# A change to a kernel

A Trainium2 kernel in raw Bass. Each change is traced through the code before it is run; then its result is given, and at the end why.

## The inputs

From the reference program:

~~~python
kernel_name = 'mk_macaron_d4_jaxref_r8_46a4c3'
~~~

The reference program's inputs, by name, type and shape:

~~~text
L0_attn_x: float32 [2, 1024, 128]
L0_attn_log_A: float32 [128]
L0_attn_B_w: float32 [128, 128]
L0_attn_B_b: float32 [128]
L0_attn_C_w: float32 [128, 128]
L0_attn_C_b: float32 [128]
L0_ffn_cn_w1: float32 [128, 128]
L0_ffn_cn_b1: float32 [128]
L0_ffn_cn_w2: float32 [128, 64]
L0_ffn_cn_b2: float32 [64]
L0_ffn_cn_w3: float32 [64, 32]
L0_ffn_cn_b3: float32 [32]
L0_ffn_cn_w4: float32 [32, 1]
L0_ffn_cn_b4: float32 [1]
L0_ffn_gc_w1: float32 [128, 64]
L0_ffn_gc_b1: float32 [64]
L0_ffn_gc_w2: float32 [64, 32]
L0_ffn_gc_b2: float32 [32]
L0_ffn_gc_w3: float32 [32, 1]
L0_ffn_gc_b3: float32 [1]
L0_ffn_adaptive_range: float32 [1]
L1_attn_Wq: float32 [128, 128]
L1_attn_bq: float32 [128]
L1_attn_Wk: float32 [128, 128]
L1_attn_bk: float32 [128]
L1_attn_Wv: float32 [128, 128]
L1_attn_bv: float32 [128]
L1_attn_Wo: float32 [128, 128]
L1_attn_bo: float32 [128]
L1_ffn_router_w: float32 [128, 8]
L1_ffn_up_w: float32 [7, 128, 512]
L1_ffn_gate_w: float32 [7, 128, 512]
L1_ffn_down_w: float32 [7, 512, 128]
L1_ffn_shared_up_w: float32 [128, 512]
L1_ffn_shared_gate_w: float32 [128, 512]
L1_ffn_shared_down_w: float32 [512, 128]
L2_attn_norm_w: float32 [128]
L2_attn_norm_b: float32 [128]
L2_attn_qkv_w: float32 [384, 128]
L2_attn_qkv_b: float32 [384]
L2_attn_proj_w: float32 [128, 128]
L2_attn_proj_b: float32 [128]
L2_ffn_w1_w: float32 [512, 128]
L2_ffn_w1_s: float32 [512]
L2_ffn_w2_w: float32 [512, 128]
L2_ffn_w2_s: float32 [512]
L2_ffn_h1_w: float32 [512, 512]
L2_ffn_h1_s: float32 [512]
L2_ffn_h2_w: float32 [512, 512]
L2_ffn_h2_s: float32 [512]
L2_ffn_w3_w: float32 [128, 512]
L2_ffn_w3_s: float32 [128]
L3_attn_norm1_w: float32 [128]
L3_attn_norm2_w: float32 [128]
L3_attn_g_wq: float32 [128, 128]
L3_attn_g_kv_down: float32 [128, 32]
L3_attn_g_k_up: float32 [32, 32]
L3_attn_g_v_up: float32 [32, 32]
L3_attn_g_wo: float32 [128, 128]
L3_attn_l_wq: float32 [128, 128]
L3_attn_l_wk: float32 [128, 32]
L3_attn_l_wv: float32 [128, 32]
L3_attn_l_wo: float32 [128, 128]
L3_ffn_Wg: float32 [128, 32]
L3_ffn_W1: float32 [32, 128, 64]
L3_ffn_W2: float32 [32, 64, 128]
L3_ffn_W3: float32 [32, 128, 64]
L3_ffn_Ws1: float32 [128, 128]
L3_ffn_Ws2: float32 [128, 128]
L3_ffn_Ws3: float32 [128, 128]
~~~

## The kernel

This version passes the check below. Parts that the changes do not touch are left out, as marked.

~~~python
from contextlib import ExitStack
import numpy as np
import concourse.bass as bass
from concourse import mybir
ALU = mybir.AluOpType
ACT = mybir.ActivationFunctionType
AX = mybir.AxisListType
F32 = mybir.dt.float32
BF16 = mybir.dt.bfloat16
U16 = mybir.dt.uint16
I32 = mybir.dt.int32
P = 128
D = 128
NB, T = 2, 1024
N = NB * T
NT = N // P
CH = 512
NC = N // CH
TPC = CH // P
LN_EPS = 1e-5
# ... lines 21 to 40 left out
CONST_COLS, CONST_W = columns([("ident", 128), ("twist", 128), ("first8", 8), ("earlier", 128), ("ones", 128), ("block_start", NT + 8)])
class Steps:
    def __init__(self, eng, sem):
        self.eng, self.sem, self.n = eng, sem, 0
    def did(self, ins):
        ins.then_inc(self.sem, 1)
        self.n += 1
        return self.n
    def after(self, n):
        self.eng.wait_ge(self.sem, n)
    def chain(self, ins):
        self.after(self.did(ins))
class Core:
    def __init__(self, nc, ctx):
        self.nc, self.ctx = nc, ctx
        self.stage_sems = []
        self.x = self.sb(ctx, "x", [P, NT, D])
        self.xn = self.sb(ctx, "xn", [P, NT, D])
        self.xnT = self.sb(ctx, "xnT", [P, N])
        self.stats = self.sb(ctx, "stats", [P, NT, 6])
        self.meanvar = self.sb(ctx, "meanvar", [P, NT, 2])
        self.rstd = self.sb(ctx, "rstd", [P, NT])
        self.zero = self.sb(ctx, "zero", [P, D])
        self.mhalf = self.sb(ctx, "mhalf", [P, NT])
        self.const = self.sb(ctx, "const", [P, CONST_W])
        self.psum = ctx.enter_context(nc.psum_tensor("psum", [P, 8, CH], F32))
    def sb(self, ctx, name, shape, dt=F32):
        return ctx.enter_context(self.nc.sbuf_tensor(name, shape, dt))
    def weight_sem(self, ctx, name):
        s = ctx.enter_context(self.nc.semaphore(name))
        self.first_stage_sem = s.num + 1
        return s
    def sem(self, ctx, name):
        s = self.nc.alloc_semaphore(name, num=self.first_stage_sem + len(self.stage_sems))
        self.stage_sems.append(s)
        return s
    def block(self, ctx):
        sems, self.stage_sems = self.stage_sems, []
        def close():
            self.nc.all_engine_barrier(sems_to_clear=range(sems[0].num, sems[-1].num + 1))
            for s in sems:
                self.nc.release_semaphore(s)
        ctx.callback(close)
        return ctx.enter_context(self.nc.Block())
    def c(self, name):
        a, w = CONST_COLS[name]
# ... lines 87 to 94 stand in the diff
        self.stat_step = core.sem(ctx, tag + "stat_step")
        self.xn_ready = core.sem(ctx, tag + "xn_ready")
        self.turned = core.sem(ctx, tag + "turned")
        self.xnT_ready = core.sem(ctx, tag + "xnT_ready")
    def vector(self, v):
# ... lines 100 to 105 stand in the diff
                v.wait_ge(self.stat_step, t + 1)
                ins = v.bn_aggr(k.meanvar[:, t, :], k.stats[:, t, :])
                ins.then_inc(self.var_ready, 1)
        def normalise(c):
            v.wait_ge(self.var_ready, TPC * (c + 1))
            v.wait_ge(self.rstd_ready, c + 1)
            for t in range(TPC * c, TPC * (c + 1)):
                v.tensor_scalar(k.xn[:, t, :], k.x[:, t, :], k.meanvar[:, t, 0:1], k.rstd[:, t:t + 1],
# ... lines 114 to 119 left out
    def pool(self, g):
        k = self.k
        for c in range(NC):
# ... lines 123 to 126 left out
            g.tensor_tensor(k.rstd[:, a:b], k.rstd[:, a:b], k.mhalf[:, a:b], ALU.pow).then_inc(self.rstd_ready, 1)
    def tensor(self, pe, c):
        k = self.k
        if c >= 2:
            pe.wait_ge(self.xnT_ready, c - 1)
        for t in range(TPC):
            pe.wait_ge(self.xn_ready, TPC * c + t + 1)
            ins = pe.transpose(k.psum[:, self.BANKS[c % 2], t * P:(t + 1) * P], k.xn[:, TPC * c + t, :], k.c("ident"))
        ins.then_inc(self.turned, 1)
    def scalar(self, act, c):
# ... lines 137 to 187 stand in the diff
        ctx_pe = core.sem(ctx, tag + "ctx_pe")
# ... lines 189 to 232 stand in the diff
                v.wait_ge(back, c + 1)
                xs = core.x[:, TPC * c:TPC * (c + 1), :].rearrange("p t d -> p (t d)")
                s.did(v.scalar_tensor_tensor(xs, core.psum[:, 4 + c, :], 0.5, xs, ALU.mult, ALU.add))
        @block.tensor
        def _(pe):
# ... lines 238 to 251 stand in the diff
                            pe.wait_ge(ctx_act, layer - 1)
                            pe.wait_ge(hid_ready, (layer - 2) * NC + 1)
                        pe.matmul(core.psum[0:ctx_cols, 4 * ((layer + 1) % 2), 0:NB], w(ctx_name, ctx_rows), ctx_in[:, :], start=True, stop=True).then_inc(ctx_pe, 1)
                        pe.wait_ge(ctx_act, layer)
                    for c in range(NC):
# ... lines 257 to 279 stand in the diff
                    ins = act.activation(g1[:, :], core.psum[0:64, 0, 0:NB], ACT.Gelu, bias=w("gc_b1", 64), scale=SUMS)
                elif layer == 1:
                    ins = act.activation(g2[:, :], core.psum[0:32, 4, 0:NB], ACT.Gelu, bias=w("gc_b2", 32))
                else:
# ... lines 284 to 313 stand in the diff
    def w(name, rows=P):
        a, n = L0_COLS[name]
        return w0[0:rows, a:a + n]
    with ExitStack() as ctx:
        ln = LayerNorm(core, ctx, tag)
        decay = core.sb(ctx, tag + "decay", [P, 1])
        decays = core.sb(ctx, tag + "decays", [P, CH])
# ... lines 321 to 329 left out
        block = core.block(ctx)
        @block.gpsimd
        def _(g):
            ln.pool(g)
        @block.scalar
        def _(act):
            act.activation(decay[:, :], w("log_A"), ACT.Sigmoid).then_inc(decay_ready, 1)
            for c in range(NC):
                ln.scalar(act, c)
                act.wait_ge(bx_pe, c + 1)
                act.activation(bx[:, c, :], core.psum[:, c, :], ACT.Identity, bias=w("B_b")).then_inc(bx_ready, 1)
        @block.tensor
        def _(pe):
# ... lines 343 to 348 left out
            for c in range(NC):
                ln.tensor(pe, c)
                pe.wait_ge(ln.xnT_ready, c + 1)
# ... lines 352 to 357 left out
        def _(v):
# ... lines 359 to 363 left out
            for c in range(NC):
# ... lines 365 to 367 left out
                first = h[:, c * CH - 1:c * CH] if c % CPB else 0.0
                v.tensor_tensor_scan(h[:, c * CH:(c + 1) * CH], decays[:, :], bx[:, c, :], first, ALU.mult, ALU.add).then_inc(h_ready, 1)
# ... lines 370 to 375 left out
def top1_stage(core, w1, w1_in, dram_experts, sorted_x, sorted_y, cleared, scattered, gathered, call, tag):
    nc = core.nc
    E, HT = 8, 4
# ... lines 379 to 381 left out
    HALF = NC // 2
# ... lines 383 to 387 left out
    with ExitStack() as ctx:
        ln = LayerNorm(core, ctx, tag)
        logit = core.sb(ctx, tag + "logit", [P, NT, E])
        prob = core.sb(ctx, tag + "prob", [P, NT, E])
        first = core.sb(ctx, tag + "first", [P, NT, E])
# ... lines 393 to 408 left out
        rows = [core.sb(ctx, f"{tag}rows{odd}", [P, D]) for odd in range(2)]
# ... lines 410 to 438 left out
        block = core.block(ctx)
        def reach(eng, sem, count):
            if not isinstance(count, int) or count > 0:
                eng.wait_ge(sem, count)
# ... lines 443 to 451 left out
        def _(sp):
# ... lines 453 to 457 left out
            def load(pair, odd):
                reach(sp, turn_pe, pair * 2 + odd - 1)
                src = blocks_x[:, bass.ds(pair * 2 + odd, 1), :].rearrange("p o d -> p (o d)")
                sp.dma_start(rows[odd][:, :], src).then_inc(rows_in[odd], 16)
# ... lines 462 to 475 left out
        def _(g):
            ln.pool(g)
            g.wait_ge(cleared, 16)
            g.wait_ge(place_ready, 2)
            g.wait_ge(ln.xn_ready, NT)
            for t in range(NT):
                to = bass.IndirectOffsetOnAxis(ap=place_in[:, t:t + 1], axis=0)
                g.indirect_dma_start(sorted_x, to, core.xn[:, t, :], None).then_inc(scattered, 16)
            g.wait_ge(spilled, 16 * (BLOCKS // 2))
            for t in range(NT):
                at = bass.IndirectOffsetOnAxis(ap=place_out[:, t:t + 1], axis=0)
                g.indirect_dma_start(routed[:, t, :], None, sorted_y, at).then_inc(gathered[t], 16)
        @block.scalar
        def _(act):
# ... lines 490 to 493 left out
            def gate(n, odd):
# ... lines 495 to 511 left out
        def _(pe):
            pe.wait_ge(w1_in, 16)
            def logits(c):
                pe.wait_ge(ln.xnT_ready, c + 1)
# ... lines 516 to 539 left out
            def turn(pair, odd):
                pe.wait_ge(rows_in[odd], pair * 16 + 16)
                reach(pe, rowsT_ready, pair * 2 + odd)
                pe.transpose(core.psum[:, TURN, 0:P], rows[odd][:, :], core.c("ident")).then_inc(turn_pe, 1)
# ... lines 544 to 591 left out
        def _(v):
# ... lines 593 to 604 left out
            v.tensor_tensor(chosen[:, :, :].rearrange("p e t -> p t e"), first[:, :, :], wide(most[:, :]), ALU.is_equal).then_inc(chosen_ready, 1)
# ... lines 606 to 673 left out
            v.wait_ge(out_read, DOWN1 + HALF)
            for t in range(HALF * HT - 1, NT):
                add_routed(t)
def mlp_stage(core, w2, w2_in, tag):
    nc = core.nc
    HT = 4
    def w(name, j=0):
        a, n = L2_COLS[name]
        return w2[:, a + j * P:a + (j + 1) * P] if n > HT else w2[:, a + j:a + j + 1]
    with ExitStack() as ctx:
        ln = LayerNorm(core, ctx, tag)
        gate = core.sb(ctx, tag + "gate", [P, 2, CH])
# ... lines 686 to 698 left out
        block = core.block(ctx)
# ... lines 700 to 702 left out
        def _(g):
            ln.pool(g)
        @block.scalar
        def _(act):
            act.wait_ge(w2_in, 16)
            for c in range(NC):
                ln.scalar(act, c)
                for j in range(HT):
# ... lines 711 to 714 left out
                    act.activation(gate[:, n % 2, :], core.psum[:, GATE[n % 2], :], ACT.Silu, scale=w("s1", j)).then_inc(silu_ready, 1)
            act.sem_inc(gelu_ready, 1)
            with act.Fori(0, NC) as c:
                for layer, dst, scale in ((0, h1, "sh1"), (1, h2, "sh2")):
                    for j in range(HT):
                        n = layer * HT + j
                        act.wait_ge(hid_pe, c * GELUS + n + 1)
                        act.activation(dst[:, j, :], core.psum[:, HID[n % 2], :], ACT.Gelu, scale=w(scale, j)).then_inc(gelu_ready, 1)
        @block.tensor
        def _(pe):
            pe.wait_ge(w2_in, 16)
            ln.tensor(pe, 0)
            for c in range(NC):
                if c + 1 < NC:
                    ln.tensor(pe, c + 1)
                pe.wait_ge(ln.xnT_ready, c + 1)
# ... lines 731 to 758 left out
        def _(v):
# ... lines 760 to 768 left out
            v.sem_inc(added, 1)
# ... lines 770 to 778 left out
class Norm:
    BANKS = (6, 7)
    def __init__(self, core, ctx, tag, src, dst, rms=False, eps=LN_EPS):
        self.k, self.src, self.dst, self.rms, self.eps = core, src, dst, rms, eps
        self.square = core.sb(ctx, tag + "square", [P, NT])
        self.stat_step = core.sem(ctx, tag + "stat_step")
        self.var_ready = core.sem(ctx, tag + "var_ready")
        self.pool_step = core.sem(ctx, tag + "pool_step")
        self.rstd_ready = core.sem(ctx, tag + "rstd_ready")
        self.xn_ready = core.sem(ctx, tag + "xn_ready")
        self.turned = core.sem(ctx, tag + "turned")
        self.xnT_ready = core.sem(ctx, tag + "xnT_ready")
# ... lines 791 to 814 left out
    def pool(self, g):
        k = self.k
        s = Steps(g, self.pool_step)
        for c in range(NC):
# ... lines 819 to 826 left out
            g.tensor_tensor(r, r, k.mhalf[:, a:b], ALU.pow).then_inc(self.rstd_ready, 1)
    def tensor(self, pe, c):
        k = self.k
        if c >= 2:
            pe.wait_ge(self.xnT_ready, c - 1)
        for t in range(TPC):
            pe.wait_ge(self.xn_ready, TPC * c + t + 1)
            ins = pe.transpose(k.psum[:, self.BANKS[c % 2], t * P:(t + 1) * P], self.dst[:, TPC * c + t, :], k.c("ident"))
        ins.then_inc(self.turned, 1)
    def scalar(self, act, c, gain=1.0, bias=0.0):
        k = self.k
        act.wait_ge(self.turned, c + 1)
        act.activation(k.xnT[:, c * CH:(c + 1) * CH], k.psum[:, self.BANKS[c % 2], :], ACT.Identity, bias=bias, scale=gain).then_inc(self.xnT_ready, 1)
def norm_stage(core, tag):
    with ExitStack() as ctx:
        ln = Norm(core, ctx, tag, core.x, core.xn)
        block = core.block(ctx)
        @block.gpsimd
        def _(g):
            ln.pool(g)
        @block.vector
        def _(v):
            ln.vector(v)
class Split:
    PARTS = 3
    def __init__(self, core, ctx, tag, rows, scratch):
        self.k, self.rows, self.scratch = core, rows, scratch
        self.parts = [core.sb(ctx, f"{tag}parts{i}", [r, self.PARTS, 2, CH], BF16) for i, r in enumerate(rows)]
        self.rest = [core.sb(ctx, f"{tag}rest{i}", [r, CH]) for i, r in enumerate(rows)]
        self.heads_pe = core.sem(ctx, tag + "heads_pe")
        self.part_ready = core.sem(ctx, tag + "part_ready")
        self.rest_ready = core.sem(ctx, tag + "rest_ready")
        self.spilled = [[core.sem(ctx, f"{tag}spilled{i}{odd}") for odd in range(2)] for i in range(2)]
# ... lines 860 to 863 left out
    def scalar(self, act, c, sources):
        for p in range(self.PARTS):
            for i, source in enumerate(sources):
                if p == 0:
                    act.wait_ge(self.heads_pe, 2 * c + i + 1)
                    if c >= 2:
                        act.wait_ge(self.spilled[i][c % 2], 16 * (c // 2))
                else:
                    act.wait_ge(self.rest_ready, self.left(c, p, i))
                    source = self.rest[i][:, :]
                act.activation(self.parts[i][:, p, c % 2, :], source, ACT.Copy).then_inc(self.part_ready, 1)
    def vector(self, v, c, sources):
        for p in range(1, self.PARTS):
            for i, source in enumerate(sources):
                v.wait_ge(self.part_ready, self.parted(c, p - 1, i))
                if p > 1:
                    v.wait_ge(self.rest_ready, self.left(c, p - 1, i))
                elif c:
                    v.wait_ge(self.rest_ready, self.left(c - 1, self.PARTS - 1, i))
                v.tensor_tensor(self.rest[i][:, :], source if p == 1 else self.rest[i][:, :], self.parts[i][:, p - 1, c % 2, :],
                                ALU.subtract).then_inc(self.rest_ready, 1)
# ... lines 885 to 896 left out
HEADS, HD = 16, 8
GROUP = 4
def rope_project_stage(core, w3, w3_in, v_all, scratch, tag):
    nc = core.nc
    QK = 2 * 2 * D
    def w(name, rows=P):
        a, n = L1_COLS[name]
        return w3[0:rows, a:a + n]
    with ExitStack() as ctx:
        ln = LayerNorm(core, ctx, tag)
# ... lines 907 to 916 left out
        block = core.block(ctx)
# ... lines 918 to 921 left out
        def _(g):
            ln.pool(g)
        @block.sync
        def _(sp):
            for c in range(NC):
                for i in range(2):
                    sp_.sync(sp, c, i)
            sp_.landed(sp)
        @block.tensor
        def _(pe):
# ... lines 932 to 934 left out
            def turn(t):
# ... lines 936 to 938 left out
                elif t == TPC:
                    pe.wait_ge(ln.xnT_ready, NC)
# ... lines 941 to 947 left out
            for t in range(NT):
                pe.wait_ge(ln.xnT_ready, t // TPC + 1)
# ... lines 950 to 959 left out
        def _(act):
            act.wait_ge(w3_in, 16)
            for c in range(NC):
                ln.scalar(act, c)
            for c in range(NC):
                sp_.scalar(act, c, [turned_bank(c, i) for i in range(2)])
# ... lines 966 to 1014 left out
def attend_causal_stage(core, masks, masks_in, v_all, scratch, kv_heads, ones, w_out, w_out_in, b_out, out, tag):
    nc = core.nc
    guard = ones is not None
    PARTS = Split.PARTS
# ... lines 1019 to 1026 left out
    SLOTS = 2 if guard else 3
    O_BANK = (6, 7)
    MAX_BANK = (4, 5)
# ... lines 1030 to 1056 left out
    with ExitStack() as ctx:
# ... lines 1058 to 1091 left out
        block = core.block(ctx)
# ... lines 1093 to 1101 left out
        def copy_o(eng, n, half):
            eng.wait_ge(pv_pe, n * BLOCKS + LAST_OF_HALF[half] + 1)
            if n:
                eng.wait_ge(o_turned, 2 * (n - 1) + half + 1)
# ... lines 1106 to 1112 left out
        def _(sp):
            def load(n):
# ... lines 1115 to 1117 left out
                for i in range(PARTS):
                    q = scratch[0][i].rearrange("b r t -> (b r) t")[n * (G * HD):(n + 1) * (G * HD), :].rearrange("(d h) t -> d (h t)", h=G)
                    sp.dma_start(at(qs, i), q.unsqueeze(0).broadcast_to([PARTS, HD, G * T])).then_inc(stack_in[slot], 16)
# ... lines 1121 to 1142 left out
        def _(g):
            s = Steps(g, set_up)
            s.chain(g.memset(vslot[:, :, :, :, :], 0.0))
            s.chain(g.memset(vslot[:, :, :, :, HD:HD + 1], 1.0))
            for n in range(GROUPS):
                if n >= 2:
                    g.wait_ge(pv_pe, (n - 1) * BLOCKS)
                a = n % GPB * VH * HD
                src = v_all[:, n // GPB * KT:(n // GPB + 1) * KT, a:a + VH * HD].rearrange("p k (h d) -> p k h d", d=HD)
                g.tensor_copy(vslot[:, n % 2, :, :, 0:HD], src).then_inc(vslot_ready, 1)
        @block.tensor
        def _(pe):
            pe.wait_ge(masks_in, 16)
            def max_unit(n, u):
# ... lines 1157 to 1164 left out
                bank = core.psum[:, MAX_BANK[count % 2], :]
# ... lines 1166 to 1177 left out
            def scores(n, u):
# ... lines 1179 to 1190 left out
                for hh in range(h0, h0 + heads):
                    bank, off = place(hh, heads, wide, count % SLOTS)
# ... lines 1193 to 1270 left out
        def _(act):
# ... lines 1272 to 1286 left out
            if guard:
                dst = ks[ROWS:KROWS, :, :, :].rearrange("r s h t -> r (s h) t").bitcast(U16)
                act.dma_start(dst, ones.unsqueeze(1).broadcast_to([PARTS, RING * VH, T])).then_inc(ones_in, 16)
# ... lines 1290 to 1303 left out
        def _(v):
            def max_unit(n, u):
# ... lines 1306 to 1311 left out
                v.tensor_reduce(most[:, h0:h0 + heads, at], src, AX.X, ALU.max).then_inc(max_read, 1)
# ... lines 1313 to 1329 left out
            def mask_probs(n, b):
                v.wait_ge(probs_ready, n * UNITS + first_unit[b + 1])
                part = probs[:, (n * BLOCKS + b) % PROBS, :, 0:P]
                v.tensor_tensor(part, part, keep[:, :].unsqueeze(1).broadcast_to([P, G, P]), ALU.mult).then_inc(masked, 1)
            def normalise(n, half):
# ... lines 1335 to 1342 left out
                v.tensor_tensor(dst, turned[:, :, :, 0:HD], sums[:, :, :].unsqueeze(3).broadcast_to([P, KPH, G, HD]), ALU.mult).then_inc(o_ready, 1)
# ... lines 1344 to 1381 left out
def attend_band_stage(core, masks, masks_in, v_all, scratch, window, w_out, w_out_in, out, also, tag):
    nc = core.nc
    PARTS = Split.PARTS
# ... lines 1385 to 1390 left out
    SLOTS = 3
# ... lines 1392 to 1395 left out
    with ExitStack() as ctx:
# ... lines 1397 to 1421 left out
        block = core.block(ctx)
# ... lines 1423 to 1425 left out
        def _(sp):
            def load(n):
                batch, head, slot = n // GPB, n % GPB, n % RING
                for i in range(PARTS):
                    rows = slice(i * PARTS * HD, (i + 1) * PARTS * HD)
                    q = scratch[0][i].rearrange("b r t -> (b r) t")[n * (G * HD):(n + 1) * (G * HD), :].rearrange("(d h) t -> d (h t)", h=G)
                    sp.dma_start(qs[rows, slot, :, :].rearrange("r h t -> r (h t)"), q.unsqueeze(0).broadcast_to([PARTS, HD, G * T])).then_inc(stack_in[slot], 16)
                    k = scratch[1].rearrange("p b (g d h) t -> p d (b g) (h t)", d=HD, h=G)[:, :, batch, head * T:(head + 1) * T]
                    sp.dma_start(ks[rows, slot, :], k).then_inc(stack_in[slot], 16)
            for n in range(GROUPS):
                if n >= RING:
                    sp.wait_ge(score_pe, (n - RING + 1) * KT)
                load(n)
        @block.gpsimd
        def _(g):
            s = Steps(g, set_up)
            s.chain(g.memset(vslot[:, :, :, :], 0.0))
            s.chain(g.memset(vslot[:, :, :, HD:HD + 1], 1.0))
            for n in range(GROUPS):
                if n >= 2:
                    g.wait_ge(pv_pe, (n - 1) * KT)
                a = n % GPB * HD
                g.tensor_copy(vslot[:, n % 2, :, 0:HD], v_all[:, n // GPB * KT:(n // GPB + 1) * KT, a:a + HD]).then_inc(vslot_ready, 1)
# ... lines 1449 to 1515 left out
        def _(act):
# ... lines 1517 to 1521 left out
            for n in range(GROUPS):
                for kt in range(KT):
# ... lines 1524 to 1527 left out
                    wide, bank = width(kt), 2 * (count % SLOTS)
                    src = core.psum[:, bank:bank + 2, 0:2 * WIDE].rearrange("p b (h q) -> p b h q", q=WIDE)[:, :, :, 0:wide]
                    dst = probs[:, count % PROBS, :, 0:wide].rearrange("p (b h) q -> p b h q", b=2)
                    act.activation(dst, src, ACT.Exp, scale=SCALE).then_inc(probs_ready, 1)
# ... lines 1532 to 1540 left out
        def _(v):
            def normalise(n, half):
# ... lines 1543 to 1550 left out
                v.tensor_tensor(dst, turned[:, :, :, 0:HD], sums[:, :, :].unsqueeze(3).broadcast_to([P, KPH, G, HD]), ALU.mult).then_inc(o_ready, 1)
# ... lines 1552 to 1558 left out
            for n in range(GROUPS):
                for kt in range(KT):
# ... lines 1561 to 1563 left out
                    v.tensor_tensor(part, part, keep[:, 0:wide].unsqueeze(1).broadcast_to([P, G, wide]), ALU.mult).then_inc(masked, 1)
# ... lines 1565 to 1575 left out
def channels_stage(core, w4, w4_in, tag):
# ... lines 1577 to 1580 left out
    def w(name, rows=P):
        a, n = L2A_COLS[name]
        return w4[0:rows, a:a + n]
    with ExitStack() as ctx:
        xr = core.sb(ctx, tag + "xr", [P, NT, D])
        ln = Norm(core, ctx, tag, core.xn, xr)
# ... lines 1587 to 1605 left out
        block = core.block(ctx)
        @block.gpsimd
        def _(g):
            ln.pool(g)
        @block.tensor
        def _(pe):
# ... lines 1612 to 1618 left out
            for c in range(NC):
                if c + 1 < NC:
                    ln.tensor(pe, c + 1)
                pe.wait_ge(ln.xnT_ready, c + 1)
# ... lines 1623 to 1647 left out
        def _(act):
            act.wait_ge(w4_in, 16)
            for c in range(NC):
                ln.scalar(act, c, gain=w("norm_w"), bias=w("norm_b"))
                act.wait_ge(v_pe, c + 1)
                act.activation(vT[:, c * CH:(c + 1) * CH], core.psum[:, 2 + c % 2, :], ACT.Identity, bias=w("v_b")).then_inc(v_ready, 1)
# ... lines 1654 to 1687 left out
def top4_stage(core, w5, w5_in, masks, select, select_in, dram_experts, tag):
    nc = core.nc
    E, TOP, CAPACITY = 32, 4, 4 * N * 4 // 32
    PAIRS = E // 2
    SLOTS = 2
    STEPS = SLOTS * NC
    PARTS = 3
# ... lines 1695 to 1698 left out
    with ExitStack() as ctx:
        ln = LayerNorm(core, ctx, tag)
# ... lines 1701 to 1716 left out
        prod = core.sb(ctx, tag + "prod", [P, 2, CH])
# ... lines 1718 to 1735 left out
        prod_ready = core.sem(ctx, tag + "prod_ready")
        hid_ready = core.sem(ctx, tag + "hid_ready")
        down_pe = core.sem(ctx, tag + "down_pe")
        block = core.block(ctx)
        @block.gpsimd
        def _(g):
            g.memset(inside[:, :, :], 1.0).then_inc(set_up, 1)
            g.memset(inside_t[:, :, :], 1.0).then_inc(set_up, 1)
            g.wait_ge(set_up, 2)
            g.memset(inside[:, :, 0:1], 0.0).then_inc(set_up, 1)
            g.memset(inside_t[:, :, 0:1], 0.0).then_inc(set_up, 1)
            g.memset(split[:, :, PARTS:P // E, :], 0.0).then_inc(set_up, 1)
            ln.pool(g)
        @block.sync
        def _(sp):
            for s in range(SLOTS):
                sp.sem_inc(slot_free[s], 1)
            sp.dma_start(slot[SLOTS][:, :, :], dram_experts[PAIRS]).then_inc(slot_in[SLOTS], 16)
            with sp.Fori(0, PAIRS // SLOTS) as i:
                for s in range(SLOTS):
                    sp.wait_ge(slot_free[s], i + 1)
                    sp.dma_start(slot[s][:, :, :], dram_experts[bass.ds(i * SLOTS + s, 1), :, :, :].rearrange("e p j d -> (e p) j d")).then_inc(slot_in[s], 16)
        @block.scalar
        def _(act):
# ... lines 1760 to 1763 left out
            def silus(n, buf, bank):
                act.wait_ge(gate_pe, n + 1)
                act.activation(silu[:, buf, :], core.psum[:, bank, :], ACT.Silu).then_inc(silu_ready, 1)
# ... lines 1767 to 1773 left out
            with act.Fori(0, PAIRS // SLOTS) as i:
                for k in range(STEPS):
                    n = i * STEPS + NC + k
                    act.wait_ge(prod_ready, i * STEPS + NC + k - 1)
                    silus(n, k % 2, G_BANK)
        @block.tensor
        def _(pe):
# ... lines 1781 to 1783 left out
            def logits(c):
                pe.wait_ge(ln.xnT_ready, c + 1)
# ... lines 1786 to 1818 left out
            def up(n, sl, c, pair):
# ... lines 1820 to 1822 left out
                pe.wait_ge(prod_ready, n)
# ... lines 1824 to 1849 left out
            with pe.Fori(0, PAIRS // SLOTS) as i:
# ... lines 1851 to 1853 left out
                def drop(k):
                    n, s, c = at(k)
                    down(n, k % 2, slot[s], c)
                    if c == NC - 1:
                        pe.wait_ge(down_pe, n + 1)
                        pe.sem_inc(slot_free[s], 1)
# ... lines 1860 to 1868 left out
        def _(v):
# ... lines 1870 to 1922 left out
            v.sem_inc(prod_ready, NC)
            def multiply(n, k):
                v.wait_ge(silu_ready, n + 1)
                v.wait_ge(up_pe, n + 1)
                v.tensor_tensor(prod[:, k % 2, :], silu[:, k % 2, :], core.psum[:, U_BANK, :], ALU.mult).then_inc(prod_ready, 1)
                v.wait_ge(prod_ready, n + 1)
                v.wait_ge(down_pe, n - 1)
                v.wait_ge(factor_pe, n - NC + 1)
                v.tensor_tensor(hid[:, k % 2, :], prod[:, k % 2, :], core.psum[:, C_BANK, :], ALU.mult).then_inc(hid_ready, 1)
# ... lines 1932 to 1938 left out
def gqa_project_stage(core, w5, w5_in, v_all, scratch, kind, tag):
# ... lines 1940 to 1945 left out
    def w(name, rows=P):
        a, n = L3_COLS[name]
        return w5[0:rows, a:a + n]
    with ExitStack() as ctx:
        xr = core.sb(ctx, tag + "xr", [P, NT, D])
        ln = Norm(core, ctx, tag, core.xn, xr, rms=True, eps=EPS)
# ... lines 1952 to 1957 left out
        HN = QK // HD
        mean = core.sb(ctx, tag + "mean", [P, TPC, HN])
        root = core.sb(ctx, tag + "root", [P, TPC, HN])
        slope = core.sb(ctx, tag + "slope", [P, TPC, HN])
# ... lines 1962 to 1970 left out
        block = core.block(ctx)
        QKV_BANK, T_BANK = (0, 1, 2, 3), (4, 5)
# ... lines 1973 to 1975 left out
        def _(g):
            ln.pool(g)
        @block.sync
        def _(sp):
            for c in range(NC):
                for i in range(2):
                    sp_.sync(sp, c, i)
            sp_.landed(sp)
        @block.tensor
        def _(pe):
# ... lines 1986 to 1988 left out
            if kind == "g":
                for c in range(NC):
                    pe.wait_ge(ln.xnT_ready, c + 1)
# ... lines 1992 to 2003 left out
            for t in range(NT):
# ... lines 2005 to 2007 left out
                pe.wait_ge(ln.xnT_ready, t // TPC + 1)
                xt = core.xnT[:, t * P:(t + 1) * P]
                bank = core.psum[:, QKV_BANK[t % TPC], :]
# ... lines 2011 to 2042 left out
        def _(v):
# ... lines 2044 to 2059 left out
            for c in range(NC):
# ... lines 2061 to 2078 left out
                s.chain(v.tensor_tensor(slope[:, :, :], root[:, :, :], root[:, :, :], ALU.mult))
                s.chain(v.tensor_tensor(slope[:, :, :], slope[:, :, :], mean[:, :, :], ALU.mult))
                s.chain(v.tensor_scalar(slope[:, :, :], slope[:, :, :], -0.5, 1.5, ALU.mult, ALU.add))
                s.chain(v.tensor_tensor(root[:, :, :], root[:, :, :], slope[:, :, :], ALU.mult))
                h4 = hc.rearrange("p t (g d h) -> p (t g) d h", d=HD, h=GROUP)
                v.tensor_tensor(h4, h4, per_head(root[:, :, :]).unsqueeze(2).broadcast_to([P, TPC * HN // GROUP, HD, GROUP]), ALU.mult).then_inc(heads_ready, 1)
            split(NC - 1)
def store_stage(core, dram_out, loads):
    nc = core.nc
    with ExitStack() as ctx:
        stored = core.sem(ctx, "stored")
        block = core.block(ctx)
        @block.sync
        def _(sp):
            sp.dma_start(dram_out.rearrange("(t p) d -> p t d", p=P), core.x[:, :, :]).then_inc(stored, 16)
            sp.wait_ge(stored, 16)
            for _, _, sem in loads:
                sp.wait_ge(sem, 16)
def build(nc, dram, dram_out):
    with ExitStack() as ctx:
        core = Core(nc, ctx)
        w0 = core.sb(ctx, "w0", [P, L0_W])
# ... lines 2101 to 2107 left out
        w0_in, w1_in, w2_in, w3_in, w4_in, w5_in, masks_in, select_in = (
            core.weight_sem(ctx, f"{n}_in") for n in ("w0", "w1", "w2", "w3", "w4", "w5", "masks", "select"))
        scattered = core.weight_sem(ctx, "scattered")
        gathered = [core.weight_sem(ctx, f"gathered{t}") for t in range(NT)]
        loads = [(w0[:, :], "w0", w0_in), (w1[:, :], "w1", w1_in), (w3[:, :], "w3", w3_in), (masks[:, :].bitcast(U16), "masks", masks_in),
                 (w2[:, :], "w2", w2_in), (w4[:, :], "w4", w4_in), (w5[:, :], "w5", w5_in), (select[:, :].bitcast(U16), "select", select_in)]
        scratch = [nc.dram_tensor(f"scratch_{n}", (Split.PARTS, NB, P, T), BF16, kind="Internal").ap() for n in "qk"]
        scratch3 = [scratch[0], nc.dram_tensor("scratch_k3", (Split.PARTS, NB, 4 * HD, T), BF16, kind="Internal").ap()]
        def part(tile, cols):
            def of(name, rows=P):
                a, n = cols[name]
                return tile[0:rows, a:a + n]
            return of
        w3_, w5_ = part(w3, L1_COLS), part(w5, L3_COLS)
        BLOCKS = N // P + 6
# ... lines 2123 to 2130 stand in the diff
        with ExitStack() as actx:
            v_all = core.sb(actx, "a1_v_all", [P, NT, D])
            rope_project_stage(core, w3, w3_in, v_all, scratch, "p1_")
            attend_causal_stage(core, masks, masks_in, v_all, scratch, HEADS, dram["ones"], w3_("o"), w3_in, (w3_("ones", 1), w3_("o_b", 1)), core.x, "a1_")
        top1_stage(core, w1, w1_in, dram["experts1"], sorted_x, sorted_y, cleared, scattered, gathered, 1, "m2_")
        mlp_stage(core, w2, w2_in, "f1_")
        norm_stage(core, "n1_")
        channels_stage(core, w4, w4_in, "h_")
        mlp_stage(core, w2, w2_in, "f2_")
        top4_stage(core, w5, w5_in, masks, select, select_in, dram["experts3"], "t1_")
        norm_stage(core, "n2_")
        for kind in "gl":
            with ExitStack() as actx:
# ... lines 2144 to 2149 left out
        top4_stage(core, w5, w5_in, masks, select, select_in, dram["experts3"], "t2_")
        store_stage(core, dram_out, loads)
def packed(cols, width, parts):
    out = np.zeros((P, width), np.float32)
    for name, a in parts.items():
        at, w = cols[name]
        a = np.asarray(a)
        if a.ndim == 1:
            a = a[:, None] if w == 1 else np.broadcast_to(a[None, :], (P, w))
        out[:a.shape[0], at:at + a.shape[1]] = a
# ... lines 2160 to 2162 left out
def laid_out(i):
    eye = np.eye(P, dtype=np.float32)
    q = P // 4
    twist = np.zeros((P, P), np.float32)
    for dst, src, sign in ((0, 2, 1), (1, 3, -1), (2, 0, -1), (3, 1, 1)):
        twist[src * q:(src + 1) * q, dst * q:(dst + 1) * q] = sign * np.eye(q)
    i = {k: np.asarray(v) for k, v in i.items()}
    def rep(v, n=P):
        return np.broadcast_to(v.reshape(1, -1), (n, v.size))
    a = {"x": i["L0_attn_x"].reshape(N, D)}
    a["const"] = packed(CONST_COLS, CONST_W, {
        "ident": eye, "twist": twist, "first8": np.broadcast_to(np.arange(8, 0, -1, dtype=np.float32), (P, 8)),
        "earlier": np.triu(np.ones((P, P)), 1), "ones": np.ones((P, P)), "block_start": P * np.broadcast_to(np.arange(NT + 8), (P, NT + 8))})
# ... lines 2176 to 2246 left out
def kernel(**inputs):
# ... lines 2248 to 2251 left out
    dram = {k[:-5]: nc.dram_tensor(k, v.shape, mybir.dt.from_np(v.dtype), kind="ExternalInput").ap() for k, v in arrays.items()}
# ... lines 2253 to 2256 left out
~~~

## The check

Each version is built for the chip and then run in the instruction-level simulator with its race detector on. The run must end, and the outputs must be finite and agree with the reference within bounds. A version can fail by a data race, a semaphore race, a deadlock, NaN or inf, wrong values, a read of memory that it has not written, or a refusal by the build. The simulator fills memory that was never written with NaN and refuses most reads of bytes that still belong to an earlier tile.

## Change 1, to the kernel above

~~~diff
--- before.py
+++ after.py
@@ -87,8 +87,9 @@
         return self.const[:, a:a + w]
 class LayerNorm:
     BANKS = (6, 7)
-    def __init__(self, core, ctx, tag):
+    def __init__(self, core, ctx, tag, x_in=None):
         self.k = core
+        self.x_in = x_in
         self.var_ready = core.sem(ctx, tag + "var_ready")
         self.eps_added = core.sem(ctx, tag + "eps_added")
         self.rstd_ready = core.sem(ctx, tag + "rstd_ready")
@@ -100,6 +101,8 @@
         k = self.k
         def statistics(c):
             tiles = range(TPC * c, TPC * (c + 1))
+            if self.x_in:
+                v.wait_ge(self.x_in[c], 16)
             for t in tiles:
                 v.bn_stats(k.stats[:, t, :], k.x[:, t, :]).then_inc(self.stat_step, 1)
             for t in tiles:
@@ -137,51 +140,46 @@
         k = self.k
         act.wait_ge(self.turned, c + 1)
         act.activation(k.xnT[:, c * CH:(c + 1) * CH], k.psum[:, self.BANKS[c % 2], :], ACT.Copy).then_inc(self.xnT_ready, 1)
-def load_stage(core, dram, loads, sorted_x, cleared):
+def first_loads(core, sp, dram, loads, sorted_x, cleared):
+    K = sorted_x.shape[0] // P
+    def chunk(c):
+        rows = dram["x"][c * CH:(c + 1) * CH, :].rearrange("(t p) d -> p t d", p=P)
+        sp.dma_start(core.x[:, TPC * c:TPC * (c + 1), :], rows).then_inc(core.x_in[c], 16)
+    chunk(0)
+    sp.dma_start(core.const[:, :], dram["const"]).then_inc(core.const_in, 16)
+    chunk(1)
+    (tile, name, sem), later = loads[0], loads[1:]
+    sp.dma_start(tile, dram[name]).then_inc(sem, 16)
+    for c in range(2, NC):
+        chunk(c)
+    for c in range(NC):
+        sp.wait_ge(core.x_in[c], 16)
+    sp.wait_ge(core.const_in, 16)
+    sp.wait_ge(sem, 16)
+    sp.wait_ge(core.zero_set, 1)
+    for tile, name, sem in later:
+        sp.dma_start(tile, dram[name]).then_inc(sem, 16)
+    sp.dma_start(sorted_x.rearrange("(k p) d -> p k d", p=P), core.zero[:, :].unsqueeze(1).broadcast_to([P, K, D])).then_inc(cleared, 16)
+def coupling_stage(core, w0, w0_in, tag, loading=None):
     nc = core.nc
-    with ExitStack() as ctx:
-        K = sorted_x.shape[0] // P
-        x_in = core.sem(ctx, "x_in")
-        mhalf_set = core.sem(ctx, "mhalf_set")
-        zero_set = core.sem(ctx, "zero_set")
-        block = core.block(ctx)
-        @block.sync
-        def _(sp):
-            sp.dma_start(core.x[:, :, :], dram["x"].rearrange("(t p) d -> p t d", p=P)).then_inc(x_in, 16)
-            sp.dma_start(core.const[:, :], dram["const"]).then_inc(x_in, 16)
-            sp.wait_ge(zero_set, 1)
-            sp.dma_start(sorted_x.rearrange("(k p) d -> p k d", p=P), core.zero[:, :].unsqueeze(1).broadcast_to([P, K, D])).then_inc(cleared, 16)
-            sp.wait_ge(x_in, 32)
-        @block.scalar
-        def _(act):
-            for tile, name, sem in loads:
-                act.dma_start(tile, dram[name]).then_inc(sem, 16)
-        @block.vector
-        def _(v):
-            v.memset(core.zero[:, :], 0.0).then_inc(zero_set, 1)
-        @block.gpsimd
-        def _(g):
-            g.memset(core.mhalf[:, :], -0.5).then_inc(mhalf_set, 1)
-            g.wait_ge(mhalf_set, 1)
-def coupling_stage(core, w0, w0_in, tag):
-    nc = core.nc
-    CYCLES, LAYERS = 3, 5
+    CYCLES, LAYERS = 3, 4
     SUMS = 1.0 / T
-    TANHS = [1] + [2 * c for c in range(1, NC)]
-    GATES = [2 * c + 3 for c in range(NC - 1)] + [2 * NC]
+    HALF = P // 2
     def w(name, rows=P):
         a, n = L0_COLS[name]
         return w0[0:rows, a:a + n]
     with ExitStack() as ctx:
-        ln = LayerNorm(core, ctx, tag)
+        ln = LayerNorm(core, ctx, tag, core.x_in if loading else None)
         hid = [core.sb(ctx, f"{tag}hid{i}", [r, NC, CH]) for i, r in enumerate((128, 64, 128))]
         gate = core.sb(ctx, tag + "gate", [P, NC, CH])
         prod = core.sb(ctx, tag + "prod", [P, NC, CH])
+        halves = core.sb(ctx, tag + "halves", [P, NC, CH])
         ctx_sum = core.sb(ctx, tag + "ctx_sum", [P, NB])
         g1 = core.sb(ctx, tag + "g1", [64, NB])
         g2 = core.sb(ctx, tag + "g2", [32, NB])
         gth = core.sb(ctx, tag + "gth", [P, NB])
         half_b = core.sb(ctx, tag + "half_b", [P, 2])
+        sign = core.sb(ctx, tag + "sign", [P, 1])
         slope = core.sb(ctx, tag + "slope", [P, 2])
         shift = core.sb(ctx, tag + "shift", [P, NB])
         sum_ready = core.sem(ctx, tag + "sum_ready")
@@ -189,44 +187,62 @@
         ctx_act = core.sem(ctx, tag + "ctx_act")
         dve_step = core.sem(ctx, tag + "dve_step")
         half_ready = core.sem(ctx, tag + "half_ready")
-        shift_ready = core.sem(ctx, tag + "shift_ready")
         pe_out = core.sem(ctx, tag + "pe_out")
         hid_ready = core.sem(ctx, tag + "hid_ready")
         gate_ready = core.sem(ctx, tag + "gate_ready")
+        swapped = [core.sem(ctx, f"{tag}swapped{c}") for c in range(NC)]
+        based = core.sem(ctx, tag + "based")
         prod_ready = core.sem(ctx, tag + "prod_ready")
         out_ready = core.sem(ctx, tag + "out_ready")
         back = core.sem(ctx, tag + "back")
         block = core.block(ctx)
         def out(c):
             return core.xnT[:, c * CH:(c + 1) * CH]
-        def bank(layer, c, odd):
-            return core.psum[:, 4 * ((layer + odd) % 2) + c, :]
+        def latest(eng, cyc, c):
+            if cyc == 0:
+                eng.wait_ge(ln.xnT_ready, c + 1)
+            else:
+                eng.wait_ge(out_ready, (cyc - 1) * NC + c + 1)
         @block.gpsimd
         def _(g):
             ln.pool(g)
+        @block.sync
+        def _(sp):
+            for cyc in range(CYCLES):
+                for c in range(NC):
+                    latest(sp, cyc, c)
+                    sp.dma_start(halves[0:HALF, c, :], out(c)[HALF:P, :]).then_inc(swapped[c], 16)
+                    sp.dma_start(halves[HALF:P, c, :], out(c)[0:HALF, :]).then_inc(swapped[c], 16)
         @block.vector
         def _(v):
             s = Steps(v, dve_step)
             v.wait_ge(w0_in, 16)
             v.tensor_scalar(half_b[:, 0:1], w("cn_b4"), 0.5, None, ALU.mult).then_inc(half_ready, 1)
             v.tensor_scalar(half_b[:, 1:2], w("gc_b3"), 0.5, None, ALU.mult).then_inc(half_ready, 1)
-            s.did(v.tensor_scalar(slope[:, 0:1], w("range"), 0.3, None, ALU.mult))
+            s.chain(v.tensor_reduce(sign[:, :], core.c("twist"), AX.X, ALU.add))
+            s.chain(v.tensor_scalar(sign[:, :], sign[:, :], -1.0, None, ALU.mult))
+            s.did(v.tensor_scalar(slope[:, 0:1], w("range"), 0.3, sign[:, 0:1], ALU.mult, ALU.mult))
             s.did(v.tensor_scalar(slope[:, 1:2], w("range"), 0.7, None, ALU.mult))
-            v.sem_inc(out_ready, NC)
             ln.vector(v)
             for b in range(NB):
                 v.wait_ge(ln.xnT_ready, NC // NB * (b + 1))
                 v.tensor_reduce(ctx_sum[:, b:b + 1], core.xnT[:, b * T:(b + 1) * T], AX.X, ALU.add).then_inc(sum_ready, 1)
             v.wait_ge(ctx_act, 3)
-            s.after(2)
+            s.after(4)
             s.chain(v.tensor_scalar(shift[:, :], gth[:, :], slope[:, 1:2], None, ALU.mult))
-            v.tensor_scalar(shift[:, :], shift[:, :], 0.1, None, ALU.add).then_inc(shift_ready, 1)
-            with v.Fori(0, CYCLES) as cyc:
+            s.chain(v.tensor_scalar(shift[:, :], shift[:, :], 0.1, sign[:, 0:1], ALU.add, ALU.mult))
+            for cyc in range(CYCLES):
                 for c in range(NC):
-                    v.wait_ge(gate_ready, cyc * (2 * NC) + GATES[c])
-                    v.wait_ge(pe_out, cyc * (LAYERS * NC) + 4 * NC + c + 1)
-                    v.wait_ge(out_ready, cyc * NC + c + 1)
-                    v.tensor_tensor(prod[:, c, :], gate[:, c, :], core.psum[:, c, :], ALU.mult).then_inc(prod_ready, 1)
+                    b = c // (NC // NB)
+                    v.wait_ge(swapped[c], 32 * (cyc + 1))
+                    v.wait_ge(pe_out, cyc * (LAYERS * NC) + c + 1)
+                    if cyc == 0:
+                        v.wait_ge(sum_ready, NB)
+                    v.scalar_tensor_tensor(out(c), halves[:, c, :], shift[:, b:b + 1], out(c), ALU.mult, ALU.add).then_inc(based, 1)
+                for c in range(NC):
+                    v.wait_ge(gate_ready, cyc * NC + c + 1)
+                    v.scalar_tensor_tensor(prod[:, c, :], gate[:, c, :], slope[:, 0:1], halves[:, c, :], ALU.mult, ALU.mult).then_inc(prod_ready, 1)
+                    v.wait_ge(based, cyc * NC + c + 1)
                     v.wait_ge(prod_ready, cyc * NC + c + 1)
                     v.tensor_tensor(out(c), out(c), prod[:, c, :], ALU.add).then_inc(out_ready, 1)
             for c in range(NC):
@@ -238,14 +254,13 @@
             pe.wait_ge(w0_in, 16)
             for c in range(NC):
                 ln.tensor(pe, c)
-            def cycle(cyc, first):
+            for cyc in range(CYCLES):
                 for c in range(NC):
-                    pe.wait_ge(ln.xnT_ready, c + 1)
-                    pe.wait_ge(out_ready, cyc * NC + c + 1)
+                    latest(pe, cyc, c)
                     pe.matmul(core.psum[:, 4 + c, :], w("cn_w1"), out(c), start=True, stop=True).then_inc(pe_out, 1)
                 for layer, name, rows, cols, ctx_name, ctx_rows, ctx_cols, ctx_in in (
                         (1, "cn_w2", 128, 64, "gc_w1", 128, 64, ctx_sum), (2, "cn_w3", 64, 128, "gc_w2", 64, 32, g1), (3, "cn_w4", 128, 128, "gc_w3", 32, 128, g2)):
-                    if first:
+                    if cyc == 0:
                         if layer == 1:
                             pe.wait_ge(sum_ready, NB)
                         else:
@@ -257,23 +272,17 @@
                         pe.wait_ge(hid_ready, cyc * (3 * NC) + (layer - 1) * NC + c + 1)
                         pe.matmul(core.psum[0:cols, 4 * ((layer + 1) % 2) + c, :], w(name, rows), hid[layer - 1][:, c, :],
                                   start=True, stop=True).then_inc(pe_out, 1)
-                for c in range(NC):
-                    pe.wait_ge(gate_ready, cyc * (2 * NC) + TANHS[c])
-                    pe.matmul(core.psum[:, c, :], core.c("twist"), out(c), start=True, stop=True).then_inc(pe_out, 1)
-            cycle(0, True)
-            with pe.Fori(1, CYCLES) as cyc:
-                cycle(cyc, False)
-            for c in range(NC):
-                pe.wait_ge(out_ready, CYCLES * NC + c + 1)
+            for c in range(NC):
+                latest(pe, CYCLES, c)
                 for t in range(TPC):
                     ins = pe.transpose(core.psum[:, 4 + c, t * P:(t + 1) * P], core.xnT[:, c * CH + t * P:c * CH + (t + 1) * P],
                                        core.c("ident"))
                 ins.then_inc(back, 1)
         @block.scalar
         def _(act):
+            for c in range(NC):
+                ln.scalar(act, c)
             act.wait_ge(w0_in, 16)
-            for c in range(NC):
-                ln.scalar(act, c)
             def global_net(layer):
                 act.wait_ge(ctx_pe, layer + 1)
                 if layer == 0:
@@ -284,30 +293,17 @@
                     act.wait_ge(half_ready, 2)
                     ins = act.activation(gth[:, :], core.psum[:, 0, 0:NB], ACT.Tanh, bias=half_b[:, 1:2], scale=0.5)
                 ins.then_inc(ctx_act, 1)
-            def cycle(cyc, first):
+            for cyc in range(CYCLES):
                 for layer, rows, bias in ((0, 128, "cn_b1"), (1, 64, "cn_b2"), (2, 128, "cn_b3")):
                     for c in range(NC):
                         act.wait_ge(pe_out, cyc * (LAYERS * NC) + layer * NC + c + 1)
                         act.activation(hid[layer][:, c, :], core.psum[0:rows, 4 * ((layer + 1) % 2) + c, :], ACT.Gelu,
                                        bias=w(bias, rows)).then_inc(hid_ready, 1)
-                        if first and c == NC - 2:
+                        if cyc == 0 and c == NC - 2:
                             global_net(layer)
-                if first:
-                    act.wait_ge(shift_ready, 1)
-                def scale(c):
-                    act.wait_ge(gate_ready, cyc * (2 * NC) + TANHS[c])
-                    b = c // (NC // NB)
-                    act.activation(gate[:, c, :], gate[:, c, :], ACT.Identity, bias=shift[:, b:b + 1], scale=slope[:, 0:1]).then_inc(gate_ready, 1)
                 for c in range(NC):
-                    act.wait_ge(out_ready, cyc * NC + c + 1)
                     act.wait_ge(pe_out, cyc * (LAYERS * NC) + 3 * NC + c + 1)
                     act.activation(gate[:, c, :], core.psum[:, c, :], ACT.Tanh, bias=half_b[:, 0:1], scale=0.5).then_inc(gate_ready, 1)
-                    if c:
-                        scale(c - 1)
-                scale(NC - 1)
-            cycle(0, True)
-            with act.Fori(1, CYCLES) as cyc:
-                cycle(cyc, False)
 def scan_stage(core, w0, tag):
     nc = core.nc
     CPB = T // CH
@@ -2123,8 +2119,11 @@
         sorted_x = nc.dram_tensor("sorted_x", ((BLOCKS + 1) * P, D), F32, kind="Internal").ap()
         sorted_y = nc.dram_tensor("sorted_y", (BLOCKS * P, D), F32, kind="Internal").ap()
         cleared = core.weight_sem(ctx, "cleared")
-        load_stage(core, dram, loads, sorted_x, cleared)
-        coupling_stage(core, w0, w0_in, "c1_")
+        core.x_in = [core.weight_sem(ctx, f"x_in{c}") for c in range(NC)]
+        core.const_in = core.weight_sem(ctx, "const_in")
+        core.zero_set = core.weight_sem(ctx, "zero_set")
+        core.mhalf_set = core.weight_sem(ctx, "mhalf_set")
+        coupling_stage(core, w0, w0_in, "c1_", lambda sp: first_loads(core, sp, dram, loads, sorted_x, cleared))
         scan_stage(core, w0, "s_")
         coupling_stage(core, w0, w0_in, "c2_")
         top1_stage(core, w1, w1_in, dram["experts1"], sorted_x, sorted_y, cleared, scattered, gathered, 0, "m1_")
~~~

### Trace

1. Hunks in order.
- `LayerNorm.__init__` gains `x_in=None`, and `statistics(c)` gains `v.wait_ge(self.x_in[c], 16)` when it is set.
- `load_stage` is removed. It held the x and const DMAs on sync, the weight DMAs on scalar, the memset of `core.zero`, the memset of `core.mhalf`, and the clearing DMA into `sorted_x`.
- `first_loads(core, sp, ...)` is added and holds the DMAs only.
- `coupling_stage` gains `loading=None`. `LAYERS` goes from 5 to 4. `halves`, `sign`, `swapped[c]` and `based` appear, and `shift_ready` goes.
- A sync block is added that swaps halves of `xnT` by DMA.
- The vector, tensor and scalar loops are unrolled, and the twist matmul is dropped.
- `build` makes `x_in[0..3]`, `const_in`, `zero_set` and `mhalf_set`, and passes a lambda as `loading`.

2. Semaphore numbering. `weight_sem` sets `first_stage_sem = s.num + 1`. The seven new ones are created after `cleared` and before the first stage, so stage semaphores start after `mhalf_set` if numbers are handed out in rising order. `close()` clears only the range of the stage's own semaphores, so `x_in` and the others keep their counts. The clear raises no conflict.

3. Swap DMAs. For chunk c, two DMAs of 64 partitions each add 16 to `swapped[c]`, and vector waits `32 * (cyc + 1)`: 32, 64, 96. Could the count pass early, with DMAs of two cycles in flight on one semaphore? The DMAs of cycle 1 follow `latest(sp, 1, c)`, that is `out_ready >= c + 1`. That add comes after vector's wait for 32, so both DMAs of cycle 0 have landed by then. 32 is met only by those two, and the sharing is clean.

4. Overwriting `halves[:, c, :]` in cycle 1. Its last reader in cycle 0 is the `prod` operation. Vector waits `prod_ready >= c + 1` before the add that raises `out_ready`, and sync waits on `out_ready`. The reuse is ordered.

5. The in-place write of `out(c)` by the `based` operation. Other readers of the old value are the layer 0 matmul, the swap DMAs and, in cycle 0, the context sums. The waits are `pe_out >= cyc * 16 + c + 1`, `swapped[c]` and `sum_ready >= NB`. Position c + 1 of a cycle's `pe_out` is matmul 0 of chunk c. The per-cycle count is 4 layers times 4 chunks = 16, which matches `LAYERS = 4`. Cycle 2 chunk 3 waits 36: 32 + 4, also right. The following add waits `based >= cyc * 4 + c + 1`, which covers the same-engine read after write.

6. PSUM banks. Layers 0 and 2 write banks 4 to 7 and layers 1 and 3 write banks 0 to 3. Layer 3 chunk c waits `hid_ready` for layer 2 chunk c, issued after the gelu reads of layer 1. In the next cycle, layer 1 follows `hid_ready` increments that scalar issues after its Tanh reads. Scalar is a strict FIFO queue, and `out_ready` of the prior cycle already depended on `gate_ready`. No bank is shared at once.

7. Arithmetic of the sign. Column sums of each row of `twist` give one value of +1 or -1 per partition. Row group 2 carries +1 into destination 0, row group 3 carries -1 into 1, row group 0 carries -1 into 2 and row group 1 carries +1 into 3. Row sums are then -1, +1, +1, -1 for groups 0 to 3. Negated: +1, -1, -1, +1. The destinations need +1 (0), -1 (1), -1 (2), +1 (3). They agree, and swapping halves maps 0 to 2 and 1 to 3. Steps count: two chains and two `did` calls make `s.after(4)` right.

8. Who loads the inputs now? Vector's first instruction in the coupling stage is `v.wait_ge(w0_in, 16)`. In the old version `w0_in` was raised by `act.dma_start(tile, dram[name]).then_inc(sem, 16)` inside `load_stage`. That block is gone. Its successor is `sp.dma_start(tile, dram[name]).then_inc(sem, 16)` in `first_loads`, reached only through the lambda bound to `loading`.

9. Where is `loading` called? Its uses in `coupling_stage` are the signature and `LayerNorm(core, ctx, tag, core.x_in if loading else None)`. The sync block opens with `for cyc in range(CYCLES):` and contains only `latest` and the two swap DMAs. The gpsimd block holds only `ln.pool(g)`. The vector block starts with `Steps` and the `w0_in` wait; the tensor block starts with `pe.wait_ge(w0_in, 16)`; the scalar block starts with `ln.scalar`. No line reads `loading(sp)`. The hunks and the printed lines between them cover the whole function, so no omitted part can hold the call. `first_loads` is defined and never run.

10. Likewise, no printed line writes `core.zero` or `core.mhalf`, and no line increments `zero_set` or `mhalf_set`. `ln.pool` takes `k.mhalf` as the exponent of `ALU.pow`, which would be a read of unwritten memory if it were reached.

11. Engine by engine at the start of `c1_`.
- Vector stops at `w0_in >= 16` with the count 0; `store_stage` waits on these semaphores and increments none.
- Tensor stops at the same value.
- Scalar calls `ln.scalar(act, 0)` and stops at `turned >= 1`, which tensor would raise.
- Sync stops in `latest(sp, 0, 0)` at `xnT_ready >= 1`, which scalar would raise.
- Gpsimd enters `ln.pool`. Its leading lines are left out; its power feeds on the variance that vector would produce under `var_ready`. Even if it did not wait there, the other four could not move.

12. Could another failure come sooner? The unwritten reads of `w0`, `const` and `x` all sit behind vector's `w0_in` wait or tensor's. The read of `mhalf` sits behind statistics that never run, with its exact wait unseen. The operands of the new vector operations are SBUF tensors with `[P, 1]` scalars of one dtype, and the swap DMAs slice partitions through dim 0, so no refusal is visible. Added space is `halves` at 8 KiB per partition while nothing large is live besides the weights; a full total cannot be formed.

13. Weighing. The certain fault on every schedule is that nothing starts the loads, so `w0_in` stays at 0 and every engine in the first coupling stage waits. The unwritten `mhalf` and `zero` rank behind it, since execution should not reach them. The forecast is a hang in the first stage.

Verdict before the run: it deadlocks (chance of passing: 2 in 100).

### Result

The version deadlocked.

~~~text
DeadlockException: Deadlock detected!
simulate(): machine quiescent with 29 timeline(s) still parked — deadlock:
  core 0 I-109: parked on SemWait { wait: SyncWait { sync_type: semaphore, id: 100, ant_name: Some("w0_in"), wait_mode: sem_ge_imm, wait_value: Some(16), wait_reg: None }, receive_overhead_ns: 7 }
  core 0 I-314: parked on SemWait { wait: SyncWait { sync_type: semaphore, id: 100, ant_name: Some("w0_in"), wait_mode: sem_ge_imm, wait_value: Some(16), wait_reg: None }, receive_overhead_ns: 12 }
  core 0 I-478: parked on SemWait { wait: SyncWait { sync_type: semaphore, id: 138, ant_name: Some("c1_turned"), wait_mode: sem_ge_imm, wait_value: Some(1), wait_reg: None }, receive_overhead_ns: 8 }
[cut]
~~~

## Trying a fix

Steps 8 to 11 found it. I-109 and I-314 wait for `w0_in` (id 100) to reach 16, I-478 for `c1_turned` (id 138) to reach 1; the message is cut there. The repair needs the missing `loading` call and both memsets; the patch also puts `const_in` waits before `ident` and `twist` are read.

~~~diff
--- before.py
+++ after.py
@@ -206,7 +206,12 @@
         @block.gpsimd
         def _(g):
+            if loading:
+                g.memset(core.mhalf[:, :], -0.5).then_inc(core.mhalf_set, 1)
+                g.wait_ge(core.mhalf_set, 1)
             ln.pool(g)
         @block.sync
         def _(sp):
+            if loading:
+                loading(sp)
             for cyc in range(CYCLES):
                 for c in range(NC):
@@ -217,5 +222,8 @@
         def _(v):
             s = Steps(v, dve_step)
+            if loading:
+                v.memset(core.zero[:, :], 0.0).then_inc(core.zero_set, 1)
             v.wait_ge(w0_in, 16)
+            v.wait_ge(core.const_in, 16)
             v.tensor_scalar(half_b[:, 0:1], w("cn_b4"), 0.5, None, ALU.mult).then_inc(half_ready, 1)
             v.tensor_scalar(half_b[:, 1:2], w("gc_b3"), 0.5, None, ALU.mult).then_inc(half_ready, 1)
@@ -253,4 +261,5 @@
         def _(pe):
             pe.wait_ge(w0_in, 16)
+            pe.wait_ge(core.const_in, 16)
             for c in range(NC):
                 ln.tensor(pe, c)
~~~

Sync now starts every load before its first swap, and its wait on `zero_set` is met by vector's memset, which precedes all of vector's waits. `mhalf` is set and waited for before `ln.pool`. The persistent `const_in` count stays at 16, so its waits also pass in `c2_`. The patch adds no tile. The remaining risk is a fault in the rewritten cycles or in left-out lines that the hang kept from running; their printed counts agree, so a pass is likely. Chance of passing: 86 in 100.

The patched version passed the check.

The run confirms that the patch as a whole cures the deadlock; no hunk was tested alone, and the patched version was not run on a chip. The `mhalf` memset and the `const_in` waits do not start a missing load: the memset keeps `ALU.pow` from reading memory before it is written. The patch keeps the chunked loads and the swaps. Vector's `const_in` wait stands before `ln.vector(v)`, though only the later `twist` reduction needs the constant, so the statistics also wait for that load. Moving that wait, vector's `w0_in` wait and the `half_b`, `sign` and `slope` lines that follow them below `ln.vector(v)` would free the statistics of chunk 0, if the left-out lines of `ln.vector` do not read the constant or `w0`.

## Why change 1 failed

The deciding rule comes from the code: a wait needs an instruction, actually emitted, that raises its semaphore; defining `first_loads` emits none. Before the change `load_stage` issued the loads and both memsets itself. The call alone would have left sync at `core.zero_set` >= 1 (not run). A chip would hang as well, since no instruction starts the load (not run); the Trainium skill's page "Debugging Trainium Hangs" lists an unsatisfiable semaphore wait as a cause.

The trace in hindsight. Step 9 decided it, with steps 8 and 11 giving the waits. One side remark is false: step 12 says "nothing large is live besides the weights", but `x`, `xn`, `xnT`, `gate` and `prod` take 8 KiB per partition each, and the three `hid` tiles 24 KiB. The verdict does not rest on it. Step 10 found the second gap, the missing memsets, which the patched version fills. The wait inside `ln.pool` was left out, and step 11 said so. The passing run supports the sign and count work of steps 3 to 7 in the simulator only.

To carry over. When a change replaces a block that issued loads by a helper handed in as a callback, find the line that calls the callback. List every memset and increment of the removed block and find where each is now emitted.
